# A change to a kernel

A Trainium2 kernel in raw Bass. Each change is traced through the code before it is run; then its result is given, and at the end why.

## The inputs

From the reference program:

~~~python
kernel_name = 'mk_adj_ffn_d1_adj_r2_6eced2'
~~~

The reference program's inputs, by name, type and shape:

~~~text
x: float32 [2048, 512]
adj: float32 [2048, 2048]
L0_ffn_shared_w1: float32 [1024, 512]
L0_ffn_shared_w2: float32 [512, 1024]
L0_ffn_expert_w1: float32 [8, 1024, 512]
L0_ffn_expert_w2: float32 [8, 512, 1024]
L0_ffn_router_w: float32 [8, 512]
L0_ffn_ln_gamma: float32 [512]
L0_ffn_ln_beta: float32 [512]
~~~

## The kernel

This version passes the check below. Parts that the changes do not touch are left out, as marked.

~~~python
from contextlib import ExitStack
import concourse.bass as bass
from concourse import mybir
ALU = mybir.AluOpType
ACT = mybir.ActivationFunctionType
F32 = mybir.dt.float32
F16 = mybir.dt.float16
BF16 = mybir.dt.bfloat16
I32 = mybir.dt.int32
I16 = mybir.dt.int16
AX_X = mybir.AxisListType.X
ds = bass.ds
P = 128
N = 2048
D = 512
F = 1024
E = 8
UNITS = E + 1
NT = N // P
DB = D // P
FB = F // P
EPS = 1e-5
# ... lines 23 to 27 left out
UNROLL = 4
# ... lines 29 to 41 left out
ROUTED_TILES = N // P + E - 1
TILES = NT + ROUTED_TILES
BASE_W = D + 1
RING = 6
AHEAD = RING - 1
PAD = N
ROUTE_TILE = 12
def build(nc, x, adj, adj_t, w1, w2, router_t, gamma, beta, out):
    with ExitStack() as ctx:
        def sb(name, shape, dt):
            return ctx.enter_context(nc.sbuf_tensor(name, shape, dt))
        def sem(name):
            return ctx.enter_context(nc.semaphore(name))
# ... lines 55 to 62 left out
        HALF = REST // 2
# ... lines 64 to 91 left out
        ht = [zf[:, r * D:(r + 1) * D].bitcast(F16) for r in range(4)] + [work[:, 10240:11264], work[:, 11264:12288]]
        xg_z = raw[:, :, :].rearrange("p b (t d) -> p (b t) d", d=D)
        SLOTS = 4
        gb = sb("gb", [P, 2, D], F32)
        xb = sb("xb", [P, 2, D], F32)
        raw_early = [xb[:, :, :].rearrange("p b d -> p (b d)"), raw[:, 0, :], raw[:, 1, :]]
        hb = sb("hb", [P, 2, 2 * D], F16)
        part = [work[:, 0:2 * HALF], work[:, 2 * HALF:4 * HALF], hb[:, 0, :], hb[:, 1, :]]
        part = [v.rearrange("p (h n) -> p h n", h=2) for v in part]
# ... lines 101 to 110 left out
        stb = sb("stb", [P, 2, 6], F32)
        mvb = sb("mvb", [P, 2, 2], F32)
        rb = sb("rb", [P, 2, 2], F32)
        power = sb("power", [P, UNROLL], F32)
# ... lines 115 to 123 left out
        rt = sb("rt", [P, DB, E], F32)
        r3 = sb("r3", [P, DB, 3, E], BF16)
# ... lines 126 to 135 left out
        lg = late([NT, E])
        mx = late([NT])
        ex = late([NT, E])
        se = late([NT])
        gate = late([NT])
        key = late([NT, E])
        top = late([NT])
        hot16 = late([NT + 1, E], F16)
        ahead_of = late([E, E])
        til = late([3, E])
        tili = late([2, E], I32)
        sel = late([NT, E])
        rr = late([2, NT], F16)
        ri = late([3, NT], I32)
        past = late([ROUTED_TILES, E])[0:1, :, :]
        lst = late([ROUTED_TILES], I32)
        tacc = late([ROUTED_TILES])[0:1, :]
        rtr = s2t.rearrange("p (d e) -> p d e", e=E)
        assert taken[0] <= 2 * NT * D // 2
        zero_row = xb[:, :, :].rearrange("p b d -> p (b d)")[:, 0:BASE_W]
# ... lines 156 to 161 left out
        assert taken[0] <= 7 * D
        first_of = sb("first_of", [P, E], F32)
        before = sb("before", [P, E, E], F32)
        unit = sb("unit", [1, TILES], I32)
        bank = [ctx.enter_context(nc.psum_tensor(f"bank{i}", [P, 512], F32)) for i in range(8)]
        acc = [bank[i][:, :] for i in range(8)]
        pst = [bank[6][:, :].bitcast(F16), bank[7][:, :].bitcast(F16)]
        pst16 = [bank[6][:, :].bitcast(I16), bank[7][:, :].bitcast(I16)]
        ps_h = [[bank[4], bank[5]], [bank[0], bank[1]]]
        ps_y = [bank[2], bank[3]]
        ps_r = bank[7]
        CNT0, LIST0 = 64, 256
        ps_cnt = bank[7][:, CNT0:CNT0 + (NT + 1) * E].rearrange("p (t e) -> p t e", e=E)
        ps_list = bank[7][:, LIST0:LIST0 + ROUTED_TILES]
        x_in = [sem("x_in0"), sem("x_in1")]
        small_in = sem("small_in")
        a_loaded = [sem(f"a_loaded{i}") for i in range(4)]
        t_loaded = [sem(f"t_loaded{i}") for i in range(2)]
        consts = sem("consts")
        const0 = sem("const0")
        tri_ok = sem("tri_ok")
        xh_seq = sem("xh_seq")
# ... lines 184 to 217 left out
        tr_ok = sem("tr_ok")
        turned = sem("turned")
        wt_ok = sem("wt_ok")
        xg_in = sem("xg_in")
        xz_in = [sem("xz_in0"), sem("xz_in1")]
        x1_ok = sem("x1_ok")
        x1_stored = sem("x1_stored")
        ln_seq = sem("ln_seq")
# ... lines 226 to 232 stand in the diff
        h_stored = [sem("h_stored0"), sem("h_stored1")]
        dinvz_ok = sem("dinvz_ok")
        s2_stored = [sem("s2_stored_early"), sem("s2_stored_shared"), sem("s2_stored_late")]
        pads_stored = sem("pads_stored")
        ht_in = [sem(f"ht_in{i}") for i in range(RING)]
        s2_in = [sem("s2_in0"), sem("s2_in1")]
        base_in = [sem("base_in0"), sem("base_in1")]
# ... lines 240 to 251 left out
        r_ok = sem("r_ok")
        l_seq = sem("l_seq")
        l_ok = sem("l_ok")
# ... lines 255 to 265 left out
        dve_waits = sem("dve_waits")
# ... lines 267 to 287 left out
        def early(rnd, s):
            if isinstance(rnd, int) and rnd < 2:
# ... lines 290 to 298 left out
        def by_dma(q):
            return isinstance(q, int) and q < EARLY_CHUNKS and q % 2 == 1
        def turn_count(q):
            return q // 2 + 1 if isinstance(q, int) and q < EARLY_CHUNKS else q + 1 - EARLY_CHUNKS // 2
        def turn_bank(q, b):
            return q // 2 % 2 if isinstance(q, int) and q < EARLY_CHUNKS else b
        def later(g, m, s):
# ... lines 306 to 308 left out
            if isinstance(m, int) and m == MIXED and s == STEPS - 2:
                return q, 2, EARLY0 - 1
            before = m <= MIXED if isinstance(m, int) else g == 0
# ... lines 312 to 314 left out
        def _(sp):
# ... lines 316 to 339 left out
            sp.dma_start(gb[:, 0, :], gamma.rearrange("(a d) -> a d", a=1).to_broadcast([P, D])).then_inc(small_in, 16)
            sp.dma_start(gb[:, 1, :], beta.rearrange("(a d) -> a d", a=1).to_broadcast([P, D])).then_inc(small_in, 16)
            sp.dma_start(rt[:, :, :], router_t.rearrange("(b p) e -> p b e", p=P)).then_inc(small_in, 16)
# ... lines 343 to 371 left out
            def macro(g, m, first):
                c0, nc_ = Y_GROUPS[g][0] * P, Y_GROUPS[g][1] * P
                for s in range(STEPS):
                    j = STEPS * (m - g * NT // STEPS) + s
                    if g == 2:
                        sp.wait_ge(atlo_ok, 2 * NT + j - 2 if j >= 3 else 2 * NT - (j == 0))
                    elif not (first and s < 2):
                        sp.wait_ge(atlo_ok, STEPS * m + s - 1)
                    sp.dma_start(at_end[:, j % 3, :] if g == 2 else at[:, s % 2, 0:nc_],
                                 adjt_j[ds(j, 1), :, c0:c0 + nc_].rearrange("a p n -> (a p) n")
                                 ).then_inc(at_end_loaded[j % 3] if g == 2 else at_loaded[s % 2], 16)
                    if isinstance(m, int) and m == 0 and s < 2:
                        turn(EARLY_CHUNKS - 3 + 2 * s)
                    if not (isinstance(m, int) and m == IDLE):
                        load_w(later(g, m - (g == 2), s), s % 2)
                if g == 0:
                    if first:
                        sp.wait_ge(z_acc, NT)
                    sp.dma_start(xg_r[:, ds(3 * m, 3), :], x_t[:, ds(3 * m, 3), :]).then_inc(xg_in, 16)
            sp.wait_ge(z_acc, Z_GROUPS[0][1])
            def columns_of(n):
                return ht[n % RING].rearrange("p (k t) -> p k t", t=P)
            def load_shared(n):
                if n >= RING:
                    sp.wait_ge(m1_ok, n - RING + 1)
                    sp.wait_ge(r_ok, n - RING + 1)
# ... lines 398 to 402 left out
                sp.dma_start(columns_of(n), h_dram[n * P:(n + 1) * P, :], transpose=True).then_inc(ht_in[n % RING], 16)
            def load_routed(n):
                sp.wait_ge(hrow_got[n % SLOTS], 16 * ((n - NT) // SLOTS) + 16)
                sp.wait_ge(m1_ok, n - RING + 1)
                sp.dma_start(columns_of(n), hslot[n % SLOTS], transpose=True).then_inc(ht_in[n % RING], 16)
            for g in range(2):
                m0 = g * NT // STEPS
                macro(g, m0, g == 0)
                with sp.Fori(m0 + 1, m0 + NT // STEPS) as m:
                    macro(g, m, False)
            for m in range(IDLE, MACROS - 1):
                macro(2, m, False)
            for n in range(2):
                load_shared(n)
            macro(2, MACROS - 1, False)
# ... lines 418 to 421 left out
            for n in range(2, RING):
# ... lines 423 to 428 left out
            for n in range(RING, NT):
# ... lines 430 to 447 left out
        def _(pool):
            def pool_wait(s, value):
                pool.wait_ge(s, value)
                pool.sem_inc(pool_waits, 1)
# ... lines 452 to 464 left out
            nc.gpsimd.memset(power[:, :], -0.5).then_inc(consts, 1)
            nc.gpsimd.affine_select(out=before[:, :, :], in_=before[:, :, :], compare_op=ALU.is_gt, fill=0.0, base=0,
                                    pattern=[[1, E], [-1, E]], channel_multiplier=0).then_inc(consts, 1)
            nc.gpsimd.iota(first_of[:, :], pattern=[[-1, E]], base=E, channel_multiplier=0,
                           allow_small_or_imprecise_dtypes=True).then_inc(consts, 1)
            pool.wait_ge(consts, 7)
            def x_root(batch):
                pool.wait_ge(xv_ok, batch + 1)
                nc.gpsimd.tensor_tensor(r4[:, 1, :], r4[:, 0, :], power[:, :], ALU.pow).then_inc(xr_ok, 1)
            def degree_root(j, b):
                pool.wait_ge(deg_ok, j + 1)
                nc.gpsimd.tensor_tensor(dv[:, b, 3:4], dv[:, b, 2:3], power[:, 0:1], ALU.pow).then_inc(deg_root, 1)
            def add_identity(j):
# ... lines 478 to 485 left out
                nc.gpsimd.tensor_tensor(square, square, ident2[:, :], ALU.add).then_inc(diag_ok, 1)
            degree_root(0, 0)
            add_identity(0)
            x_root(0)
            for i in range(NT // UNROLL - 1):
                for s in range(UNROLL):
                    degree_root(UNROLL * i + s + 1, (s + 1) % 2)
                    add_identity(UNROLL * i + s + 1)
                x_root(i + 1)
# ... lines 495 to 509 stand in the diff
                        pool.wait_ge(h_stored[b], slot_count(t + b, b))
                        nc.gpsimd.tensor_copy(hb[:, b, 0:D], xb[:, b, :]).then_inc(hhi_ok, 1)
                    pool.wait_ge(hhi_ok, t + b + 1)
                    nc.gpsimd.tensor_tensor(hb[:, b, D:2 * D], xb[:, b, :], hb[:, b, 0:D],
                                            ALU.subtract).then_inc(hlo_ok, 1)
                for b in range(2):
                    pool_wait(hlo_ok, t + b + 1)
# ... lines 517 to 523 stand in the diff
            for b in range(2):
                pool.wait_ge(h_stored[b], 16 * NT // 2)
            nc.gpsimd.memset(zero_row, 0.0).then_inc(zero_ok, 1)
            pool.wait_ge(zero_ok, 1)
            pool.dma_start(h_dram[N:N + P, :], zero_row[:, 0:D].bitcast(F16)).then_inc(pads_stored, 16)
            pool.dma_start(base_dram[N:N + P, :], zero_row).then_inc(pads_stored, 16)
            nc.gpsimd.iota(tile_no, pattern=[[1, ROUTED_TILES]], base=0, channel_multiplier=0,
                           allow_small_or_imprecise_dtypes=True).then_inc(route_consts, 1)
# ... lines 532 to 540 left out
            def gather_h(n):
                if n >= NT + SLOTS:
                    pool_wait(ht_in[(n - SLOTS) % RING], 16 * ((n - SLOTS) // RING) + 16)
# ... lines 544 to 569 left out
        def _(act):
# ... lines 571 to 586 left out
            def x_moment(batch, k):
# ... lines 588 to 591 left out
                if not (isinstance(batch, int) and batch == 1 and k == 0):
# ... lines 593 to 602 left out
            def stream_round(i, last):
                for s in range(UNROLL):
                    if not last:
                        for k in BEFORE.get(s, ()):
                            x_moment(i + 1, k)
                    high_s(UNROLL * i + s, s, isinstance(i, int) and i == 0 and s < 2)
                    high_u(i, s)
                    if not last:
# ... lines 611 to 614 left out
            def part_high(k):
# ... lines 616 to 623 left out
                nc.scalar.activation(part[k % 4][:, 0, :], kept[:, k // NT, k % NT, :], ACT.Copy,
# ... lines 625 to 631 left out
            def sums(chunk, b, src, first=False):
# ... lines 633 to 635 left out
                for a in range(2):
                    if not (isinstance(q, int) and q == 0 and a == 0):
                        act.wait_ge(abs_ok, 2 * q + a)
                    nc.scalar.activation(junk[:, :], src[:, a * D:(a + 1) * D], ACT.Abs,
# ... lines 640 to 672 left out
            def high(g, J, b, first=False):
                nc_ = Y_GROUPS[g][1] * P
                src, dst = at[:, b, 0:nc_], hl[:, b, 0, 0:nc_]
                if g == 2:
                    k = J - 2 * NT
                    src, dst = at_end[:, k % 3, :], hl_end[:, k % 3, 0, :]
# ... lines 679 to 684 left out
                nc.scalar.activation(dst, src, ACT.Copy, scale=A_SCALE).then_inc(athi_ok, 1)
            def macro(g, m, first, norm_t=None, x1_from=None):
                high_step = 0 if g < 2 or x1_from is not None else 1
                for s in range(STEPS):
                    b = s % 2
                    if not (first and s < 2) and (s != 1 or x1_from is None):
                        high(g, STEPS * m + s, b)
                    past = g == 2 and not (isinstance(m, int) and m == IDLE)
                    mm = m - past
                    if s >= LAG:
                        if not (isinstance(m, int) and m == IDLE):
                            store_w(later(g, mm, s - LAG), (s - LAG) % 2)
                    elif first and s:
                        store_w(early(ROUNDS - 1, s - LAG + early_count(ROUNDS - 1)), (s - LAG) % 2)
                    elif not (first or isinstance(m, int) and m == IDLE + 1):
                        store_w(later(g, mm - 1, s - LAG + STEPS), (s - LAG) % 2)
                    if not (isinstance(m, int) and m == IDLE):
                        act.wait_ge(raw_loaded[b], 32 * mm + 16 * (s // 2) + 16)
                        sums(later(g, mm, s), b, raw[:, b, :])
                    if norm_t is not None and s == high_step:
                        for e in range(2):
                            h_high(norm_t + e, e)
                    if s == 0 and x1_from is not None:
                        high(g, STEPS * m + 1, 1)
                        store_x1(g - 1, x1_from)
            def h_high(t, b):
                act.wait_ge(h_ok, t + 1)
                if not (isinstance(t, int) and t < 2):
                    act.wait_ge(h_stored[b], slot_count(t, b))
                nc.scalar.activation(hb[:, b, 0:D], xb[:, b, :], ACT.Copy).then_inc(hhi_ok, 1)
# ... lines 715 to 720 left out
            def store_s2(part, c0, c1, base):
                act.wait_ge(s2t_ok, part + 1)
                for k in range(4):
                    act.dma_start(s2_rows[k, c0:c1, :], s2t[32 * k + c0 - base:32 * k + c1 - base, :]
                                  ).then_inc(s2_stored[part], 16)
# ... lines 726 to 730 left out
            macro(0, 0, True)
            store_s2(0, EARLY0, CHUNKS, S2_FROM[0])
            with act.Fori(1, 4) as m:
                macro(0, m, False)
            macro(1, 4, False, x1_from=xg_r[:, 0:6, :])
            store_s2(1, 0, 4, S2_FROM[1])
            act.wait_ge(x1_stored, 48)
            macro(1, 5, False)
            with act.Fori(6, 8) as m:
                macro(1, m, False, 2 * m - 12)
            macro(2, 8, False, 4, x1_from=xg_r[:, 6:12, :])
            act.wait_ge(x1_stored, 96)
            macro(2, 9, False, 6)
            for m in range(10, MACROS):
                macro(2, m, False, 2 * m - 12)
# ... lines 746 to 748 left out
            nc.scalar.activation(junk[:, 0:1], power[:, 0:1], ACT.Silu)
            store_x1(2, xg_z)
            def tile(n, b, lead):
                for half in range(2):
                    act.wait_ge(pre_ok, 2 * n + half + 1)
                    if lead >= 1:
                        act.wait_ge(h1lo_ok, 2 * n + half - 1)
                    cols = slice(half * 512, half * 512 + 512)
                    nc.scalar.activation(h1[:, cols], pre[:, cols], ACT.Silu).then_inc(h1_ok, 1)
# ... lines 758 to 764 stand in the diff
            def shared_store(n, b):
                act.wait_ge(y_ok, n + 1)
                act.dma_start(base_dram[ds(n * P, P), 0:D], base_t[:, b, 0:D]).then_inc(y_stored[b], 16)
            def store_gate():
                act.wait_ge(gate_ok, 1)
                act.dma_start(base_dram[0:N, D:D + 1].rearrange("(t p) a -> p (t a)", p=P), gate,
                              allow_slow_non_contiguous=True).then_inc(gate_stored, 16)
# ... lines 772 to 775 left out
            def shared_tile(n, r):
                tile(n, r % 2, min(n, 2) if isinstance(n, int) else 2)
                if not (isinstance(n, int) and n < 2):
                    next_base(n, r % 2)
                if not (isinstance(n, int) and n == 0):
                    shared_store(n - 1, (r + 1) % 2)
            for n in range(2):
                shared_tile(n, n)
            store_s2(2, 4, EARLY0, S2_FROM[2])
            with act.Fori(1, ROUTE_TILE // 2) as i:
                for b in range(2):
                    shared_tile(2 * i + b, b)
            act.wait_ge(l_ok, NT + 1)
            nc.scalar.activation(ex[:, :, :], lg[:, :, :], ACT.Exp).then_inc(e_ok, 1)
            for n in range(ROUTE_TILE, NT):
                shared_tile(n, n % 2)
# ... lines 792 to 801 left out
        def _(dve):
            def chained(ins, s, value):
                ins.then_inc(s, 1)
                dve.wait_ge(s, value)
            dve.wait_ge(consts, 7)
            def x_stats(batch, s):
                t = UNROLL * batch + s
                chained(nc.vector.bn_stats(st4[:, s, :], xhat[:, ds(t, 1), :].rearrange("p a d -> p (a d)")),
                        xh_seq, XOPS * batch + 2 * s + 1)
                dve.sem_inc(dve_waits, 1)
                nc.vector.bn_aggr(mv4[:, s, :], st4[:, s, :]).then_inc(xh_seq, 1)
            def x_first():
                dve.wait_ge(xh_seq, XOPS)
                nc.vector.tensor_scalar(r4[:, 0, :], mv4[:, :, 1], EPS, None, ALU.add).then_inc(xv_ok, 1)
                chained(nc.vector.tensor_scalar(mv4[:, :, 0], mv4[:, :, 0], -1.0, None, ALU.mult), nm_ok, 1)
            def x_mean(batch):
                dve.wait_ge(xab_ok, 2 * UNROLL * batch - UNROLL)
                nc.vector.tensor_scalar(mv4[:, :, 0], xsum[:, 0, :], -1.0 / D, None, ALU.mult).then_inc(nm_ok, 1)
            def x_var(batch):
                dve.wait_ge(xab_ok, 2 * UNROLL * batch)
                nc.vector.tensor_scalar(r4[:, 0, :], xsum[:, 1, :], 1.0 / D, EPS, ALU.mult, ALU.add).then_inc(xv_ok, 1)
            def x_scales(batch, first):
# ... lines 824 to 827 left out
                nc.vector.tensor_scalar(r4[:, 2, :], r4[:, 1, :], U_SCALE, None, ALU.mult)
                nc.vector.scalar_tensor_tensor(out=r4[:, 3, :], in0=mv4[:, :, 0], scalar=U_SCALE, in1=r4[:, 1, :],
                                               op0=ALU.mult, op1=ALU.mult).then_inc(xc_ok, 1)
            def sums_of(j, s):
# ... lines 832 to 834 left out
                nc.vector.scalar_tensor_tensor(out=a_in[:, s, 0:G0_COLS], in0=a_in[:, s, 0:G0_COLS], scalar=1.0,
                                               in1=t_in[:, b, 0:G0_COLS], op0=ALU.mult, op1=ALU.add,
                                               accum_out=rs[:, b, 0:1]).then_inc(sum_ok, 1)
                halves = lambda v: v.rearrange("p (g n) -> p g n", g=2)
                nc.vector.scalar_tensor_tensor(out=kept[:, :, ds(j, 1), :].rearrange("p g j n -> p g (j n)"),
                                               in0=halves(a_in[:, s, G0_COLS:N]), scalar=1.0,
                                               in1=halves(t_in[:, b, G0_COLS:N]), op0=ALU.mult, op1=ALU.add,
# ... lines 842 to 845 left out
                chained(nc.vector.tensor_scalar(deg, rs[:, b, 0:1], rs[:, b, 1:2], 0.5, ALU.add, ALU.mult), deg_seq, j + 1)
                nc.vector.tensor_scalar(safe, deg, 1.0, 1e-30, ALU.add, ALU.max).then_inc(deg_ok, 1)
            def dinv_of(j, b):
                deg, root = dv[:, b, 1:2], dv[:, b, 3:4]
                dve.wait_ge(deg_root, j + 1)
                nc.vector.scalar_tensor_tensor(out=dinv[:, ds(j, 1)], in0=deg, scalar=-1.0, in1=root,
                                               op0=ALU.is_gt, op1=ALU.mult).then_inc(dinv_ok, 1)
            def lows(j, s):
                b = s % 2
                dve.wait_ge(shi_ok, j + 1)
                nc.vector.scalar_tensor_tensor(out=hl_z[:, b, 1, :], in0=a_in[:, s, 0:G0_COLS], scalar=A_SCALE,
                                               in1=hl_z[:, b, 0, :], op0=ALU.mult, op1=ALU.subtract).then_inc(slo_ok, 1)
                xj = xhat[:, ds(j, 1), :].rearrange("p a d -> p (a d)")
                dve.wait_ge(uhi_ok, j + 1)
                nc.vector.scalar_tensor_tensor(out=u_lo[:, ds(j * D, D)], in0=xj, scalar=dinv[:, ds(j, 1)],
                                               in1=u_hi[:, ds(j * D, D)], op0=ALU.mult,
                                               op1=ALU.subtract).then_inc(ulo_ok, 1)
            def stream_round(i, last):
                for s in range(UNROLL):
                    j = UNROLL * i + s
                    more = s < UNROLL - 1 or not last
                    first = isinstance(i, int) and i == 0 and s == 0
# ... lines 868 to 871 left out
                    if not last and s == 2:
                        x_mean(i + 1)
                    if not last and s == 3:
# ... lines 875 to 879 left out
                if not last:
# ... lines 881 to 893 left out
            nc.vector.tensor_scalar(dinvz[:, :], dinv[:, :], 0.5 / A_SCALE, None, ALU.mult).then_inc(dinvz_ok, 1)
            def part_low(k):
                dve.wait_ge(parthi_ok, k + 1)
                nc.vector.scalar_tensor_tensor(out=part[k % 4][:, 1, :], in0=kept[:, k // NT, k % NT, :],
                                               scalar=A_SCALE, in1=part[k % 4][:, 0, :], op0=ALU.mult,
                                               op1=ALU.subtract).then_inc(partlo_ok, 1)
            def z_low(g):
                t0, count, banks = Z_GROUPS[g]
                for k in range(count):
                    dve.wait_ge(zhi_ok, t0 + k + 1)
                    nc.vector.scalar_tensor_tensor(out=z_lo[:, t0 + k, :], in0=acc[banks[k]],
                                                   scalar=dinvz[:, t0 + k:t0 + k + 1], in1=z_hi[:, t0 + k, :],
                                                   op0=ALU.mult, op1=ALU.subtract).then_inc(zlo_ok, 1)
            def ternary(chunk, b, src, first=False):
# ... lines 908 to 912 left out
                else:
                    k, width, scale, total = 1, F, s2[:, ds(c, 1)], thr[:, b, 1, 1:2]
                    nc.vector.tensor_scalar(total, asum[:, b, 0:1], asum[:, b, 1:2], None, ALU.add).then_inc(w_seq, 1)
                    n += 1
                    dve.wait_ge(w_seq, base + n)
                nc.vector.tensor_scalar(scale, total, 1.0 / width, QMIN, ALU.mult, ALU.max)
                nc.vector.tensor_scalar(thr[:, b, 0, 0:k], total, 1.0 / width, QMIN, ALU.mult, ALU.max).then_inc(w_seq, 1)
# ... lines 920 to 929 left out
                for a in range(k):
                    cols = slice(a * width, (a + 1) * width)
                    words, rows = steps16[:, b, cols], src[:, cols]
# ... lines 933 to 935 left out
                    ins = nc.vector.tensor_scalar(words, rows, thr[:, b, 0, a:a + 1], None, ALU.mult)
                if kind == 1:
                    dve.sem_inc(w_seq, 1)
# ... lines 939 to 952 left out
            early_round(0)
            early_round(1)
            z_low(1)
            early_round(2)
            early_round(3)
            def turn_s2(part, done):
                dve.wait_ge(tern_ok, done)
# ... lines 960 to 993 stand in the diff
                if g == 2:
                    src, dst = at_end[:, (J - 2 * NT) % 3, :], hl_end[:, (J - 2 * NT) % 3, :, :]
# ... lines 996 to 1003 stand in the diff
                        low(g, STEPS * m + s, b)
                    if s == 0 and x1_from is not None:
                        x1_of_group(g - 1, x1_from)
                        low(g, STEPS * m + 1, 1)
# ... lines 1008 to 1014 stand in the diff
                if g < 2:
                    dve.wait_ge(xg_in, 16 * Y_GROUPS[2][0] // 3)
                dve.wait_ge(p2_step, NT * (g + 1))
                for k in range(count):
                    if g == 2 and k % 2 == 0:
                        dve.wait_ge(xz_in[k // 2], 16)
                    nc.vector.scalar_tensor_tensor(out=xg[:, k, :], in0=acc[k], scalar=1.0 / (A_SCALE * U_SCALE),
                                                   in1=x_rows[:, k, :], op0=ALU.mult, op1=ALU.add).then_inc(x1_ok, 1)
            r_n = [0]
            def rstep(ins):
                r_n[0] += 1
                chained(ins, r_seq, r_n[0])
            dve.wait_ge(small_in, 48)
            rstep(nc.vector.tensor_copy(r3[:, :, 0, :], rt[:, :, :]))
            rstep(nc.vector.tensor_tensor(rtr[:, :, :], rt[:, :, :], r3[:, :, 0, :], ALU.subtract))
# ... lines 1030 to 1035 stand in the diff
            macro(0, 0)
            turn_s2(0, EARLY_CHUNKS)
            with dve.Fori(1, 4) as m:
                macro(0, m)
# ... lines 1040 to 1046 stand in the diff
            macro(2, MACROS - 1)
            x1_of_group(2, xg_z)
            LO = 2
            def tile(n, b, shared, lead, u, between=()):
                for half in range(2):
                    dve.wait_ge(m1_ok, n + 1)
                    if lead >= 1:
                        dve.wait_ge(h1_ok, 2 * n + half - 1)
                    nc.vector.tensor_tensor(
                        pre[:, half * 512:(half + 1) * 512].rearrange("p (f t) -> p f t", f=4),
                        ps_h[b][half][:, :].rearrange("p (f t) -> p f t", f=4),
                        s1[:, ds(u * FB + half * 4, 4)].rearrange("p (f a) -> p f a", a=1).to_broadcast([P, 4, P]),
                        ALU.mult).then_inc(pre_ok, 1)
                for work_, *args in between:
                    work_(*args)
                for half in range(2):
                    dve.wait_ge(h1hi_ok, 2 * n + half + 1)
                    cols = slice(half * 512, half * 512 + 512)
# ... lines 1065 to 1074 stand in the diff
                                               op0=ALU.is_equal, op1=ALU.mult).then_inc(l_ok, 1)
            def output(n, b, shared, lead):
                dve.wait_ge(m2_ok, n + 1)
                if shared:
                    if lead == 0:
                        dve.wait_ge(s2_in[1], 16)
                    dve.wait_ge(base_in[b], slot_count(n, b) + 16)
                else:
# ... lines 1083 to 1087 left out
                chained(nc.vector.scalar_tensor_tensor(out=scaled, in0=ps_y[b][:, :], scalar=1.0 / U_SCALE, in1=scale,
                                                       op0=ALU.mult, op1=ALU.mult), y_seq, n + 1)
                if shared:
                    nc.vector.tensor_tensor(base_t[:, b, 0:D], base_t[:, b, 0:D], scaled, ALU.add).then_inc(y_ok, 1)
                else:
                    nc.vector.scalar_tensor_tensor(out=o_t[:, b, :], in0=scaled, scalar=base_t[:, b, D:D + 1],
                                                   in1=base_t[:, b, 0:D], op0=ALU.mult, op1=ALU.add).then_inc(y_ok, 1)
            def shared_tile(n, r, routes=(), between=()):
                lead = min(n, 2) if isinstance(n, int) else 2
                tile(n, r % 2, True, lead, 0, between)
# ... lines 1098 to 1111 stand in the diff
                for b in range(2):
                    shared_tile(2 * i + b, b, [2 * i + b + AHEAD])
            shared_tile(ROUTE_TILE - 2, 0, [NT - 1])
            q = [0]
            def rs_(ins):
                q[0] += 1
                chained(ins, rt_seq, q[0])
            column = lambda v, width: v.rearrange("p (t a) -> p t a", a=1).to_broadcast([P, NT, width])
            dve.wait_ge(l_ok, NT)
            rs_(nc.vector.tensor_reduce(top, key[:, :, :], AX_X, ALU.max))
            nc.vector.memset(hot16[:, NT:NT + 1, :], 0.0)
            nc.vector.tensor_tensor(hot16[:, 0:NT, :], key[:, :, :], column(top, E), ALU.is_equal).then_inc(hot_ok, 1)
            nc.vector.tensor_tensor(lg[:, :, :], lg[:, :, :], column(mx, E), ALU.subtract).then_inc(l_ok, 1)
# ... lines 1125 to 1127 left out
            rs_(nc.vector.tensor_scalar(til[:, 0, :], ps_cnt[:, NT, :], float(P - 1), None, ALU.add))
# ... lines 1129 to 1131 left out
            rs_(nc.vector.tensor_tensor(ahead_of, til[:, 1:2, :].to_broadcast([P, E, E]), before[:, :, :], ALU.mult))
            rs_(nc.vector.tensor_reduce(til[:, 2, :], ahead_of, AX_X, ALU.add))
            rs_(nc.vector.tensor_scalar(til[:, 0, :], til[:, 2, :], float(P), None, ALU.mult))
            rs_(nc.vector.tensor_tensor(sel[:, :, :], ps_cnt[:, 0:NT, :], til[:, 0:1, :].to_broadcast([P, NT, E]),
                                        ALU.add))
            rs_(nc.vector.tensor_tensor(sel[:, :, :], sel[:, :, :], hot16[:, 0:NT, :], ALU.mult))
            rs_(nc.vector.tensor_reduce(top, sel[:, :, :], AX_X, ALU.add))
# ... lines 1139 to 1151 left out
            nc.vector.tensor_tensor(tile_tok, tile_tok, column(tok_pad, ROUTED_TILES), ALU.mult).then_inc(slots_ok, 1)
            dve.wait_ge(e_ok, 1)
            rs_(nc.vector.tensor_reduce(se, ex[:, :, :], AX_X, ALU.add))
            nc.vector.reciprocal(gate, se).then_inc(gate_ok, 1)
            rs_(nc.vector.tensor_tensor(past, tile_no[0:1, :].rearrange("p (t a) -> p t a", a=1
                                                                        ).to_broadcast([1, ROUTED_TILES, E]),
                                        til[0:1, 2:3, :].to_broadcast([1, ROUTED_TILES, E]), ALU.is_ge))
            rs_(nc.vector.tensor_reduce(tacc, past, AX_X, ALU.add))
            nc.vector.tensor_copy(unit[:, NT:TILES], tacc).then_inc(unit_ok, 1)
            def list_of_tokens():
                dve.wait_ge(list_ok, 1)
                nc.vector.tensor_scalar(lst, ps_list, float(PAD), None, ALU.add).then_inc(lst_ok, 1)
            shared_tile(ROUTE_TILE + 1, 1, [], [(list_of_tokens,)])
            for n in range(ROUTE_TILE + 2, NT):
                shared_tile(n, n % 2)
# ... lines 1167 to 1186 left out
        def _(pe):
# ... lines 1188 to 1191 left out
            def block_j(j, s, start, last_one=False):
                pe.wait_ge(ulo_ok, j + 1)
                for k in range(Z_GROUPS[0][1]):
                    c = slice(k * P, (k + 1) * P)
                    last = parts(acc[k], hl_z[:, s % 2, 0, c], hl_z[:, s % 2, 1, c], u_hi[:, ds(j * D, D)],
                                 u_lo[:, ds(j * D, D)], start)
                    if last_one:
                        last.then_inc(z_acc, 1)
                if not last_one:
                    last.then_inc(p1_step, 1)
            pe.wait_ge(consts, 7)
            def turn_w(chunk, b, first):
# ... lines 1204 to 1208 left out
                if not isinstance(q, int) or q >= EARLY_CHUNKS:
# ... lines 1210 to 1212 left out
                for k in range(8):
                    dst = (k % 4) * 2 + k // 4 if kind == 1 else k
                    last = nc.tensor.transpose(pst[bank_][:, dst * P:(dst + 1) * P], tern[:, b, k * P:(k + 1) * P], ident[:, :])
                last.then_inc(tr_ok, 1)
# ... lines 1217 to 1220 left out
            def early_round(g, rnd, first):
                t0, count, banks = Z_GROUPS[g]
                opening, closing = rnd == 2 * (g - 1), rnd == 2 * g - 1
                for k8 in range(ROUND_STEPS):
# ... lines 1225 to 1227 left out
                    for k in range(count):
                        if opens:
                            pe.wait_ge(zlo_ok, EVICTED[g][k])
                        s_jk = [part[k8 % 4][:, h, k * P:(k + 1) * P] for h in range(2)]
                        last = parts(acc[banks[k]], *s_jk, u_hi[:, ds(j * D, D)], u_lo[:, ds(j * D, D)], opens)
                        if closes:
                            last.then_inc(z_acc, 1)
                    if not closes:
                        last.then_inc(rest_step, 1)
# ... lines 1237 to 1248 left out
            Z_LAST = {bank: t0 + k + 1 for t0, count, banks in Z_GROUPS for k, bank in enumerate(banks)}
            def macro(g, m, first):
                t0, count = Y_GROUPS[g]
                for s in range(STEPS):
                    b = s % 2
                    late_turn = first and g == 1 and s == 1
                    idle = isinstance(m, int) and m == IDLE
                    if s and not (late_turn or idle):
                        turn_w(later(g, m - (g == 2), s - 1), (s - 1) % 2, False)
                    elif s == 0 and isinstance(m, int) and m == 0:
                        turn_w(early(ROUNDS - 1, early_count(ROUNDS - 1) - 1), 1, False)
                    elif s == 0 and not (isinstance(m, int) and m == IDLE + 1):
                        turn_w(later(g, m - 1 - (g == 2 and not idle), STEPS - 1), 1, False)
                    pe.wait_ge(atlo_ok, STEPS * m + s + 1)
                    j = STEPS * (m - g * NT // STEPS) + s
                    zj_hi = z_hi[:, ds(j, 1), :].rearrange("p a d -> p (a d)")
                    zj_lo = z_lo[:, ds(j, 1), :].rearrange("p a d -> p (a d)")
                    opens = first and s == 0 and g == 0
                    for k in (2, 3, 4, 5, 0, 1) if opens else range(count):
                        if opens:
                            pe.wait_ge(zlo_ok, Z_LAST[k])
                        if first and s == 0 and g:
                            pe.wait_ge(x1_ok, Y_GROUPS[g - 1][0] + k + 1)
                        c = slice(k * P, (k + 1) * P)
                        s_jk = [(hl_end[:, j % 3, h, c] if g == 2 else hl[:, b, h, c]) for h in range(2)]
                        last = parts(acc[k], *s_jk, zj_hi, zj_lo, first and s == 0)
                    last.then_inc(p2_step, 1)
                    if late_turn:
                        turn_w(later(g, m, 0), 0, False)
            for g in range(2):
                m0 = g * NT // STEPS
                macro(g, m0, True)
                with pe.Fori(m0 + 1, m0 + NT // STEPS) as m:
                    macro(g, m, False)
            for m in range(IDLE, MACROS):
                macro(2, m, m == IDLE)
            turn_w(later(2, MACROS - 2, STEPS - 1), 1, False)
            def columns_in(n):
                pe.wait_ge(ht_in[n % RING], 16 * (n // RING) + 16)
            def first_product(n, u):
# ... lines 1289 to 1292 left out
                for f in range(FB):
                    for d in range(DB):
                        w = w1t[:, ds(u * (4 * CHUNK) + (f // 2) * CHUNK + d * 2 * P + (f % 2) * P, P)]
                        for h in range(2):
                            c = (h * DB + d) * P
                            last = nc.tensor.matmul(ps_h[b][f // 4][:, (f % 4) * P:(f % 4 + 1) * P], w,
                                                    ht[n % RING][:, c:c + P], start=(f % 4 == 0 and d == 0 and h == 0),
                                                    stop=False, skip_group_check=True)
# ... lines 1301 to 1312 stand in the diff
            def second_product(n, u, ahead=None):
                b, nxt = n % 2, None
                pe.wait_ge(h1lo_ok, 2 * n + 2)
                if n >= 2:
                    pe.wait_ge(y_ok, n - 1)
                for f in range(FB):
                    if f == FB // 4 and ahead is not None:
                        nxt = load_unit(ahead)
                    w = w2t[:, ds(u * (4 * CHUNK), 4 * CHUNK)].rearrange("p (d f c) -> p f d c", d=DB, f=FB)[:, f, :, :]
                    for h in range(2):
                        last = nc.tensor.matmul(ps_y[b][:, :].rearrange("p (d c) -> p d c", d=DB),
                                                h1hl[:, b, h, f * P:(f + 1) * P], w,
                                                start=(f == 0 and h == 0), stop=False, skip_group_check=True)
                last.then_inc(m2_ok, 1)
# ... lines 1327 to 1341 left out
            for n in range(2, AHEAD + 1):
# ... lines 1343 to 1346 left out
            for n in range(AHEAD + 1, ROUTE_TILE - 1):
                first_product(n, 0)
                second_product(n - 1, 0)
                logits(n + AHEAD)
# ... lines 1351 to 1354 left out
            nc.tensor.matmul(ps_r[:, CNT0:CNT0 + (NT + 1) * E], tri[:, :], hot_all, start=True, stop=False,
                             skip_group_check=True)
            for t in range(1, NT + 1):
                last = nc.tensor.matmul(ps_r[:, CNT0 + t * E:CNT0 + (NT + 1) * E], ones[:, :],
                                        hot_all[:, 0:(NT + 1 - t) * E], start=False, stop=t == NT, skip_group_check=True)
            last.then_inc(cnt_ok, 1)
# ... lines 1361 to 1364 left out
            for t in range(NT):
                last = nc.tensor.matmul(ps_list, lane_hot[:, :, t], tile_tok[:, t, :], start=t == 0, stop=t == NT - 1,
                                        skip_group_check=True)
            last.then_inc(list_ok, 1)
# ... lines 1369 to 1401 left out
~~~

## The check

Each version is built for the chip and then run in the instruction-level simulator with its race detector on. The run must end, and the outputs must be finite and agree with the reference within bounds. A version can fail by a data race, a semaphore race, a deadlock, NaN or inf, wrong values, a read of memory that it has not written, or a refusal by the build. The simulator fills memory that was never written with NaN and refuses most reads of bytes that still belong to an earlier tile.

## Change 1, to the kernel above

~~~diff
--- before.py
+++ after.py
@@ -226,7 +226,6 @@
         ln_var = sem("ln_var")
         ln_root = sem("ln_root")
         ln_normed = sem("ln_normed")
-        h_seq = sem("h_seq")
         h_ok = sem("h_ok")
         hhi_ok = sem("hhi_ok")
         hlo_ok = sem("hlo_ok")
@@ -495,15 +494,10 @@
             for s in range(UNROLL - 1):
                 degree_root(NT - UNROLL + s + 1, (s + 1) % 2)
                 add_identity(NT - UNROLL + s + 1)
-            def norm_pair(t, alone=False):
-                for r in range(2):
-                    pool.wait_ge(ln_var, t + r + 1)
-                    nc.gpsimd.tensor_tensor(rb[:, :, 1], rb[:, :, 0], power[:, 0:2], ALU.pow).then_inc(ln_root, 1)
-                for b in range(2):
-                    pool.wait_ge(ln_normed, t + b + 1)
-                    nc.gpsimd.tensor_tensor(xb[:, b, :], xb[:, b, :], gb[:, 0, :], ALU.mult).then_inc(h_seq, 1)
-                    pool.wait_ge(h_seq, t + b + 1)
-                    nc.gpsimd.tensor_tensor(xb[:, b, :], xb[:, b, :], gb[:, 1, :], ALU.add).then_inc(h_ok, 1)
+            def norm_pair(t, alone=False, pair=None):
+                pair = t // 2 if pair is None else pair
+                pool.wait_ge(ln_var, pair + 1)
+                nc.gpsimd.tensor_tensor(rb[:, :, 1], rb[:, :, 0], power[:, 0:2], ALU.pow).then_inc(ln_root, 1)
                 for b in range(2):
                     if alone:
                         pool.wait_ge(h_ok, t + b + 1)
@@ -517,7 +511,7 @@
                     pool.dma_start(h_dram[ds((t + b) * P, P), :], hb[:, b, :]).then_inc(h_stored[b], 16)
             pool.wait_ge(small_in, 48)
             with pool.Fori(0, Y_GROUPS[2][0] // 2) as i:
-                norm_pair(2 * i)
+                norm_pair(2 * i, pair=i)
             norm_pair(12, True)
             norm_pair(14, True)
             pool.wait_ge(hlo_ok, NT)
@@ -758,7 +752,7 @@
                     if lead >= 2:
                         act.wait_ge(m2_ok, n - 1)
                     if lead == 1:
-                        act.wait_ge(ln_seq, 5 * 12 + 6)
+                        act.wait_ge(ln_normed, 14)
                         act.wait_ge(x1_stored, 16 * NT // 2)
                     act.wait_ge(h1_ok, 2 * n + half + 1)
                     nc.scalar.activation(h1hl[:, b, 0, cols], h1[:, cols], ACT.Copy, scale=U_SCALE).then_inc(h1hi_ok, 1)
@@ -960,34 +954,32 @@
                 if part:
                     dve.wait_ge(s2_stored[part - 1], 64)
                 nc.vector.transpose(s2t[:, :], s2[:, S2_FROM[part]:S2_FROM[part] + 32]).then_inc(s2t_ok, 1)
-            def norm_parts(part, t):
+            def norm_parts(part, t, pair=None):
+                pair = t // 2 if pair is None else pair
                 if isinstance(t, int) and t >= 12:
                     x1 = [xg_z[:, t - 12 + b, :] for b in range(2)]
                 else:
                     x1 = [xg_r[:, ds(t + b, 1), :].rearrange("p a d -> p (a d)") for b in range(2)]
-                n = 5 * t + (4 if part == 1 else 0)
-                src = x1
                 if part == 0:
                     dve.wait_ge(x1_ok, t + 2)
-                if part:
-                    src = [xb[:, b, :] for b in range(2)]
-                    dve.wait_ge(ln_root, t + part)
                     for b in range(2):
-                        nc.vector.tensor_scalar(src[b], x1[b] if part == 1 else src[b], mvb[:, b, 0:1], rb[:, b, 1:2],
-                                                ALU.subtract, ALU.mult).then_inc(ln_seq if part == 1 else ln_normed, 1)
-                if part == 2:
+                        nc.vector.bn_stats(stb[:, b, :], x1[b]).then_inc(ln_seq, 1)
+                    for b in range(2):
+                        dve.wait_ge(ln_seq, 2 * t + 1 + b)
+                        dve.sem_inc(dve_waits, 1)
+                        nc.vector.bn_aggr(mvb[:, b, :], stb[:, b, :]).then_inc(ln_seq, 1)
+                    dve.wait_ge(ln_seq, 2 * t + 4)
+                    nc.vector.tensor_scalar(rb[:, :, 0], mvb[:, :, 1], 1.0 + EPS, EPS * EPS, ALU.mult,
+                                            ALU.add).then_inc(ln_var, 1)
                     return
+                dve.wait_ge(ln_root, pair + 1)
                 for b in range(2):
-                    if part == 1:
-                        dve.wait_ge(ln_seq, n + 1 + b)
-                    nc.vector.bn_stats(stb[:, b, :], src[b]).then_inc(ln_seq, 1)
-                n += 2 if part == 1 else 0
+                    nc.vector.scalar_tensor_tensor(out=xb[:, b, :], in0=x1[b], scalar=mvb[:, b, 0:1], in1=gb[:, 0, :],
+                                                   op0=ALU.subtract, op1=ALU.mult).then_inc(ln_normed, 1)
                 for b in range(2):
-                    dve.wait_ge(ln_seq, n + 1 + b)
-                    dve.sem_inc(dve_waits, 1)
-                    nc.vector.bn_aggr(mvb[:, b, :], stb[:, b, :]).then_inc(ln_seq, 1)
-                dve.wait_ge(ln_seq, n + 4)
-                nc.vector.tensor_scalar(rb[:, :, 0], mvb[:, :, 1], EPS, None, ALU.add).then_inc(ln_var, 1)
+                    dve.wait_ge(ln_normed, t + b + 1)
+                    nc.vector.scalar_tensor_tensor(out=xb[:, b, :], in0=xb[:, b, :], scalar=rb[:, b, 1:2],
+                                                   in1=gb[:, 1, :], op0=ALU.mult, op1=ALU.add).then_inc(h_ok, 1)
             def low(g, J, b):
                 nc_ = Y_GROUPS[g][1] * P
                 src, dst = at[:, b, 0:nc_], hl[:, b, :, 0:nc_]
@@ -996,8 +988,8 @@
                 dve.wait_ge(athi_ok, J + 1)
                 nc.vector.scalar_tensor_tensor(out=dst[:, 1, :], in0=src, scalar=A_SCALE, in1=dst[:, 0, :],
                                                op0=ALU.mult, op1=ALU.subtract).then_inc(atlo_ok, 1)
-            NORM_STEPS = {0: (), 1: (0, 1, 2), 2: (0, 2, 3)}
-            def macro(g, m, norm_t=None, x1_from=None):
+            NORM_STEPS = {0: (), 1: (0, 2), 2: (0, 2)}
+            def macro(g, m, norm_t=None, x1_from=None, norm_pair=None):
                 for s in range(STEPS):
                     b = s % 2
                     if not (isinstance(m, int) and m == 0 and s < 2) and (s != 1 or x1_from is None):
@@ -1008,7 +1000,7 @@
                     if not (isinstance(m, int) and m == IDLE):
                         ternary(later(g, m - (g == 2), s), b, raw[:, b, :])
                     if norm_t is not None and s in NORM_STEPS[g]:
-                        norm_parts(NORM_STEPS[g].index(s), norm_t)
+                        norm_parts(NORM_STEPS[g].index(s), norm_t, norm_pair)
             def x1_of_group(g, xg):
                 t0, count = Y_GROUPS[g]
                 x_rows = xg if g < 2 else raw[:, :, :].rearrange("p b (t d) -> p (b t) d", d=D)
@@ -1030,6 +1022,7 @@
             rstep(nc.vector.tensor_copy(r3[:, :, 1, :], rtr[:, :, :]))
             rstep(nc.vector.tensor_tensor(rtr[:, :, :], rtr[:, :, :], r3[:, :, 1, :], ALU.subtract))
             nc.vector.tensor_copy(r3[:, :, 2, :], rtr[:, :, :]).then_inc(r3_ok, 1)
+            dve.wait_ge(small_in, 48)
             low(0, 0, 0)
             z_low(2)
             low(0, 1, 1)
@@ -1040,7 +1033,7 @@
             turn_s2(1, EARLY_CHUNKS + 4 * STEPS)
             macro(1, 4, x1_from=xg_r[:, 0:6, :])
             with dve.Fori(5, 8) as m:
-                macro(1, m, 2 * m - 10)
+                macro(1, m, 2 * m - 10, norm_pair=m - 5)
             macro(2, 8, 6, x1_from=xg_r[:, 6:12, :])
             for m in range(9, MACROS - 1):
                 macro(2, m, 2 * m - 10)
@@ -1065,10 +1058,11 @@
                     nc.vector.scalar_tensor_tensor(out=h1hl[:, b, 1, cols], in0=h1[:, cols], scalar=U_SCALE,
                                                    in1=h1hl[:, b, 0, cols], op0=ALU.mult,
                                                    op1=ALU.subtract).then_inc(h1lo_ok, 1)
-            def route(n):
+            def route(n, r=None):
+                c = (n if r is None else r) % 2 * 3 * E
                 row = lambda v: v[:, ds(n, 1), :].rearrange("p a e -> p (a e)")
                 dve.wait_ge(r_ok, n + 1)
-                chained(nc.vector.tensor_reduce(row(lg), ps_r[:, 0:3 * E].rearrange("p (a e) -> p e a", e=E),
+                chained(nc.vector.tensor_reduce(row(lg), ps_r[:, c:c + 3 * E].rearrange("p (a e) -> p e a", e=E),
                                                 AX_X, ALU.add), l_seq, LO * n + 1)
                 chained(nc.vector.tensor_reduce(mx[:, ds(n, 1)], row(lg), AX_X, ALU.max), l_seq, LO * n + 2)
                 nc.vector.scalar_tensor_tensor(out=row(key), in0=row(lg), scalar=mx[:, ds(n, 1)], in1=first_of[:, :],
@@ -1098,14 +1092,13 @@
                 if not (isinstance(n, int) and n == 0):
                     output(n - 1, (r + 1) % 2, True, min(n - 1, 2) if isinstance(n, int) else 2)
                 for t in routes:
-                    route(t)
+                    route(t, r + AHEAD if not isinstance(t, int) else t)
             shared_tile(0, 0, [], [(route, 0), (norm_parts, 0, 12)])
             turn_s2(2, 2 * CHUNKS)
             norm_parts(1, 12)
-            shared_tile(1, 1, [2], [(route, 1), (norm_parts, 2, 12)])
-            norm_parts(0, 14)
+            shared_tile(1, 1, [2], [(route, 1), (norm_parts, 0, 14)])
             shared_tile(2, 0, [4], [(route, 3), (norm_parts, 1, 14)])
-            shared_tile(3, 1, [6], [(route, 5), (norm_parts, 2, 14)])
+            shared_tile(3, 1, [6], [(route, 5)])
             shared_tile(4, 0, [8], [(route, 7)])
             shared_tile(5, 1, [10], [(route, 9)])
             with dve.Fori(3, ROUTE_TILE // 2 - 1) as i:
@@ -1301,12 +1294,13 @@
                 last.then_inc(m1_ok, 1)
             def logits(n):
                 columns_in(n)
-                if n:
-                    pe.wait_ge(l_ok, n)
+                if n >= 2:
+                    pe.wait_ge(l_ok, n - 1)
+                slot = n % 2 * 3 * E
                 for d in range(DB):
                     for h in range(2):
                         c = (h * DB + d) * P
-                        last = nc.tensor.matmul(ps_r[:, 0:3 * E], ht[n % RING][:, c:c + P],
+                        last = nc.tensor.matmul(ps_r[:, slot:slot + 3 * E], ht[n % RING][:, c:c + P],
                                                 r3[:, d, :, :].rearrange("p a e -> p (a e)"),
                                                 start=(d == 0 and h == 0), stop=False, skip_group_check=True)
                 last.then_inc(r_ok, 1)
~~~

### Trace

1. The diff, in order.
 - Semaphore `h_seq` is deleted.
 - Pool `norm_pair`: one `pow` per pair on `rb`. The gamma/beta ops move off Pool. Its call passes `pair=i`.
 - ACT `tile`, `lead == 1`: the wait `ln_seq >= 66` becomes `ln_normed >= 14`.
 - DVE `norm_parts`: three parts become two, using `stb`, `mvb`, `rb`, `xb`, `gb`, `ln_seq`, `ln_var`, `ln_root`, `ln_normed`, `h_ok`.
 - `NORM_STEPS` and `macro` take the new parts and a `norm_pair` argument.
 - A second `dve.wait_ge(small_in, 48)` is added.
 - `route` reads `ps_r` at column `c`, either 0 or 24. Calls pass the parity.
 - The `shared_tile(0..3)` schedule changes.
 - PE `logits(n)` writes `ps_r` (bank 7) at slot `n % 2 * 24` and waits `l_ok >= n - 1` instead of `n`.

2. Is the single norm equal to the double one? Before, variance v was normalised with v+EPS, then the result's variance v/(v+EPS) with another EPS. The combined root is of v + EPS(v+EPS) = v(1+EPS) + EPS². The new `tensor_scalar(rb[:, :, 0], mvb[:, :, 1], 1.0 + EPS, EPS * EPS, ...)` gives exactly that. Then xb = (x1−mean)·gamma, and then xb·root + beta. The values agree.

3. Do the counts agree? Part 0 adds 4 to `ln_seq` per pair, and 4·(t/2) = 2t. At t=0 the waits are 1, 2 and 4; at t=6 they are 13, 14 and 16; at t=14, 29, 30 and 32. All match. `ln_var` and `ln_root` add 1 per pair: pair 0 waits 1 and pair 7 waits 8. `ln_normed` adds 2 per pair, so t=12 waits 13 and 14. `h_ok` reaches 16. The DVE loop m=5..7 gives t=0, 2, 4 with `norm_pair=m - 5` = 0, 1, 2. m=8..10 gives t=6, 8, 10, pairs 3 to 5. Pool's loop gives i=0..5, then 12 and 14. These close.

4. Can DVE overwrite `xb` while the previous pair is being split? DVE part 1 waits `ln_root >= pair+1`. Pool issues that `pow` only after `pool_wait(hlo_ok, t + b + 1)` of the previous pair, and each `hlo` op waited on `hhi_ok`. Both readers of `xb` are finished. The same chain orders the rewrite of `rb[:, :, 1]`: `h_ok` follows the read of the root, `hhi_ok` follows `h_ok`, and `hlo_ok` follows `hhi_ok`. `rb[:, :, 0]` is rewritten only after DVE has waited on that pair's `ln_root`. Closed.

5. Does DVE read its own results too early? The Trainium skill's VectorE page warns that a same-engine read after write needs a semaphore. `bn_aggr` waits on `ln_seq`, the variance op waits 2t+4, and the second `scalar_tensor_tensor` waits `ln_normed >= t + b + 1`. `gb` is covered by `small_in >= 48`, already waited before `rstep`. The operands are all SBUF and legal. Closed.

6. Can the new placement deadlock? DVE m=7, s=2 (t=4) needs Pool to finish t=2, which needs ACT `h_high(2)` and `h_high(3)` in macro 7 at s=0. Those need `h_ok` 3 and 4 from DVE macro 6. At m=9, s=2 (t=8), ACT's `h_high(6, 7)` is at s=1, before it. In the tail, `norm_parts(0, 12)`, `(1, 12)`, `(0, 14)`, `(1, 14)` run in that order, with Pool needing only `h_ok` between. ACT tile 1 waits `ln_normed` 14, issued before DVE enters `shared_tile(1)`. No cycle.

7. Does the ACT wait still guard the same bytes? The old 66 = 64 + 2 was met by the two part 1 ops of t=12 that read `x1`. The new 14 is met by the two part 1 ops of t=12 that read `x1`. It is the same point in the dataflow. Closed.

8. Are the `ps_r` slots right by index? Slots are columns 0..23 and 24..47, below `CNT0` = 64. `logits(2)` waits `l_ok >= 1`, so `route(0)` has read slot 0; `logits(15)` waits 14, so `route(13)` has read slot 1. In the DVE loop, `route(t, r + AHEAD)` with b=0 gives parity 5%2=1 for t = 2i+5, which is odd. With b=1 it gives 6%2=0 for an even t. Bytes are never reused early.

9. Is byte disjointness enough? `ps_r = bank[7]`, and both slots are in one 2 KiB bank over all 128 partitions. The Trainium skill's PSUM page says a TensorE write and a VectorE read of the same bank and quadrant at the same time collide, even at disjoint columns, and that ordering must be by bank. The question is whether anything orders `route(n-1)`'s `tensor_reduce` of `ps_r` before `logits(n)`'s matmuls.

10. Take n=11. PE runs `first_product(6, 0)`, `second_product(5, 0)`, `logits(11)`. `second_product(5)` waits `h1lo_ok >= 12` and `y_ok >= 4`. On DVE, `shared_tile(5)` does tile 5 (`h1lo_ok` 12), then `output(4)`, then `route(10)`. So `route(10)` comes after everything PE waited on, except `l_ok`, and `logits(11)` now asks only `l_ok >= 10`, which `route(9)` gives. The read of columns 0..23 by `route(10)` and the write of columns 24..47 by `logits(11)` are unordered. At n=15, `route(14)` against `logits(15)` is the same. The old `l_ok >= n` was the edge that ordered them.

11. How near in time are they? The PE lines for tiles 0 to 5 are left out. DVE takes two routes per tile there (`route 3` and `4` at tile 2), so PE must issue logits faster than one per tile in that stretch. If two logits stand close together, DVE released by `r_ok` 4 reads slot 1 while PE writes slot 0. In the printed stretch, `second_product`'s 16 matmuls stand between, which gives slack but no order.

12. Does `start=True` of `logits(n)` also damage the other slot's values? It clears the bank's written bits, not its data, and the other slot's group has already finished on the in-order PE. On values alone the logits survive.

13. Forecast. The norm rewrite closes on counts, hazards and algebra. The riskiest new access is `logits(n)` into bank 7 while `route(n-1)` reads that bank, with the ordering edge relaxed and no other wait replacing it. That is a PSUM bank conflict if the detector works by bank. If it works only by bytes, or only by actual overlap that never happens, the version passes. A data race is the likelier result.

Verdict before the run: it fails with a data race (chance of passing: 42 in 100).

### Result

The version failed with a data race.

~~~text
PsumBankConflict: PSUM bank conflict (core 0): PE WRITE(bank7) and the earlier DVE READ(bank7) both use PSUM bank 7, partitions 0-31, and nothing orders them: the earlier instruction is DVE instruction #673 and engine PE is only synchronized with DVE instructions through #668.
Prior Instruction I-4368 : DVE TensorReduce wait:S[r_ok]>=1 out=[dt.float32@zreg_set+6658:[[8192, 128], [1, 8]]] in=[dt.float32@bank7_set:[[512, 128], [1, 8], [8, 3]]] op=AluOpType.add axis=AxisListType.X  update:S[l_seq]++1
Current Instruction I-7248 :  PE Matmult wait:S[ht_in1]>=16 out=[dt.float32@bank7_set+24:[[512, 128], [1, 24]]] in=[dt.bfloat16@r3_set:[[96, 128], [1, 24]], dt.float16@zreg_set+1024:[[16384, 128], [1, 128]]] start_tensor_calc=True stop_tensor_calc=False tile_size=(128, 128) tile_position=(0, 0) 
~~~

## Trying a fix

Steps 9 and 10 found it, here at n=1: `r_ok>=1` marks `route(0)` reading bank 7, and `ht_in1`, `bank7_set+24` mark `logits(1)`, whose relaxed `l_ok` wait is skipped. One repair is to order route(n-1) before logits(n); restoring that wait does so.

~~~diff
--- before.py
+++ after.py
@@ -1295,6 +1295,6 @@
             def logits(n):
                 columns_in(n)
-                if n >= 2:
-                    pe.wait_ge(l_ok, n - 1)
+                if n:
+                    pe.wait_ge(l_ok, n)
                 slot = n % 2 * 3 * E
                 for d in range(DB):
~~~

`l_ok` reaches n only after `route(n - 1)` has finished its `ps_r` read, so no two logits and route accesses meet in bank 7. The routes stand in the same order and the same `shared_tile` calls as in the passing kernel, so the restored wait should bring no deadlock. The alternating columns stay below `CNT0`. What remains is a fault in the norm rewrite that this one hid; its counts and reuse waits close in steps 3 to 7. Chance of passing: 88 in 100.

The patched version passed the check.

The run confirms that the restored wait closes the reported conflict, and the check found no second fault behind it; the patched version was not run on a chip. The patch cures the fault, since one shared bank needs this order. It gives up the relaxed wait: `logits(n)` can no longer run beside `route(n - 1)`, so the second slot of columns has lost its purpose. Keeping that overlap would take a second bank.

## Why change 1 failed

The deciding rule, from the Trainium skill's PSUM page, is that accesses by two engines must be ordered per bank and quadrant; disjoint columns do not help. Before the change, the wait `l_ok` >= n gave that order, because only the end of `route(n - 1)` brings the count to n.

A chip is harmed if the two overlap: the page measured `PSUM_COLLISION` for this pairing, disjoint columns included, and wrong data in colliding reads, less of it for smaller footprints. How often the two overlap in this kernel was not measured.

The trace in hindsight. The forecast was right. Steps 9 and 10 decided it. The trace worked the case at n=11; the reported pair is the earliest one, where the relaxed wait is absent.

Step 11 is false for one tile: "DVE takes two routes per tile there" over tiles 0 to 5. Tile 0 takes only `route` 0; tiles 1 to 5 take two each. That step also guessed at PE lines left out, and its "`second_product`'s 16 matmuls stand between" leaves out the 64 matmuls of `first_product` that the printed loop puts there too. Step 10's list of PE waits leaves out any in the omitted head of `first_product`, and the printed `ht_in` wait that `logits` takes through `columns_in`. Step 6's "Pool needing only `h_ok` between" is too narrow: the printed `norm_pair` also waits `ln_var` and, when alone, `h_stored`.

The result settles step 13's doubt about bytes: the check reports two engines in one bank on the same partitions, where nothing orders them, even if their columns are disjoint. The patched version keeps the norm rewrite of steps 2 to 7, so the simulator does not object to it.

To carry over. When a PSUM accumulator is split into two slots so that a wait can be relaxed by one step, check that the slots lie in different banks, or in different 32-partition quadrants of one bank, and test the first trips where the relaxed wait vanishes altogether.
